# A change to a kernel

A Trainium2 kernel in Tile. Each change is traced through the code before it is run; then its result is given, and at the end why.

## The reference

~~~python
import numpy as np
import jax
import jax.numpy as jnp
def _softmax(x, axis=-1):
    return jax.nn.softmax(x, axis=axis)
def _gelu(x):
    return jax.nn.gelu(x, approximate=True)
def _silu(x):
    return jax.nn.silu(x)
def _sigmoid(x):
    return jax.nn.sigmoid(x)
def _layernorm(x, axis=-1, eps=1e-5):
    m = jnp.mean(x, axis=axis, keepdims=True)
    v = jnp.var(x, axis=axis, keepdims=True)
    return (x - m) / jnp.sqrt(v + eps)
def _scatter_add(tgt, idx, src, axis=0):
    return tgt.at[idx].add(src)
def _segment_sum(src, seg, n):
    return jax.ops.segment_sum(src, seg, n)
kernel_name = 'mk_conv_preact_d2_conv_nchw256_f8a961'
def setup_inputs(seed: int = 0):
    np.random.seed(seed)
    _w = jnp.asarray
    def _rec_inputs():
        import jax
        import jax.numpy as jnp
        _gk = jax.random.key(seed)
        x = -0.0002928 + 1 * jax.random.normal(jax.random.fold_in(_gk, 1), (4, 256, 64, 64), jnp.float32)
        return x
    x = _rec_inputs()
    def _L0_conv_setup():
        import jax, jax.numpy as jnp
        import numpy as np
        from jax import lax
        NUM_HEADS = 8
        HEAD_DIM = 32
        DIM = NUM_HEADS * HEAD_DIM
        SR = 2
        B, H, W = (4, 64, 64)
        key = jax.random.key(seed)
        ks = jax.random.split(key, 6)
        x = jax.random.normal(ks[0], (B, DIM, H, W), dtype=jnp.float32)
        Wq = jax.random.normal(ks[1], (DIM, DIM), dtype=jnp.float32) * (1.0 / np.sqrt(DIM))
        Wk = jax.random.normal(ks[2], (DIM, DIM, SR, SR), dtype=jnp.float32) * (1.0 / np.sqrt(DIM * SR * SR))
        Wv = jax.random.normal(ks[3], (DIM, DIM, SR, SR), dtype=jnp.float32) * (1.0 / np.sqrt(DIM * SR * SR))
        rel_h = jax.random.normal(ks[4], (1, NUM_HEADS, HEAD_DIM, 1, H // SR), dtype=jnp.float32)
        rel_w = jax.random.normal(ks[5], (1, NUM_HEADS, HEAD_DIM, W // SR, 1), dtype=jnp.float32)
        return {'x': x, 'Wq': Wq, 'Wk': Wk, 'Wv': Wv, 'rel_h': rel_h, 'rel_w': rel_w}
    _L0_conv_all = _L0_conv_setup()
    _L0_conv_in = {k: v for k, v in _L0_conv_all.items() if k in ('Wq', 'Wk', 'Wv', 'rel_h', 'rel_w', )}
    del _L0_conv_all
    def _L1_conv_setup():
        import jax, jax.numpy as jnp
        import numpy as np
        from jax import lax
        DIM = 256
        NUM_HEADS = 8
        AREA = 4
        HEAD_DIM = DIM // NUM_HEADS
        def _conv1x1(x, w, b):
            return jnp.einsum('bchw,oc->bohw', x, w) + b[None, :, None, None]
        def _dwconv7(x, w, b):
            y = lax.conv_general_dilated(x, w, window_strides=(1, 1), padding=[(3, 3), (3, 3)], dimension_numbers=('NCHW', 'OIHW', 'NCHW'), feature_group_count=x.shape[1])
            return y + b[None, :, None, None]
        key = jax.random.key(seed)
        ks = jax.random.split(key, 7)
        B, C, H, W = (4, DIM, 64, 64)
        x = jax.random.normal(ks[0], (B, C, H, W), dtype=jnp.float32)
        s = 0.02
        w_qkv = jax.random.normal(ks[1], (3 * C, C), dtype=jnp.float32) * s
        b_qkv = jnp.zeros((3 * C,), dtype=jnp.float32)
        w_pe = jax.random.normal(ks[2], (C, 1, 7, 7), dtype=jnp.float32) * s
        b_pe = jnp.zeros((C,), dtype=jnp.float32)
        w_proj = jax.random.normal(ks[3], (C, C), dtype=jnp.float32) * s
        b_proj = jnp.zeros((C,), dtype=jnp.float32)
        return {'x': x, 'w_qkv': w_qkv, 'b_qkv': b_qkv, 'w_pe': w_pe, 'b_pe': b_pe, 'w_proj': w_proj, 'b_proj': b_proj}
    _L1_conv_all = _L1_conv_setup()
    _L1_conv_in = {k: v for k, v in _L1_conv_all.items() if k in ('w_qkv', 'b_qkv', 'w_pe', 'b_pe', 'w_proj', 'b_proj', )}
    del _L1_conv_all
    return {
        "x": x,
        "L0_conv_Wq": _L0_conv_in["Wq"],
        "L0_conv_Wk": _L0_conv_in["Wk"],
        "L0_conv_Wv": _L0_conv_in["Wv"],
        "L0_conv_rel_h": _L0_conv_in["rel_h"],
        "L0_conv_rel_w": _L0_conv_in["rel_w"],
        "L1_conv_w_qkv": _L1_conv_in["w_qkv"],
        "L1_conv_b_qkv": _L1_conv_in["b_qkv"],
        "L1_conv_w_pe": _L1_conv_in["w_pe"],
        "L1_conv_b_pe": _L1_conv_in["b_pe"],
        "L1_conv_w_proj": _L1_conv_in["w_proj"],
        "L1_conv_b_proj": _L1_conv_in["b_proj"],
    }
def reference(x, L0_conv_Wq, L0_conv_Wk, L0_conv_Wv, L0_conv_rel_h, L0_conv_rel_w, L1_conv_w_qkv, L1_conv_b_qkv, L1_conv_w_pe, L1_conv_b_pe, L1_conv_w_proj, L1_conv_b_proj):
    import jax
    import jax.numpy as jnp
    def _L0_conv_ref(x, Wq, Wk, Wv, rel_h, rel_w):
        import jax, jax.numpy as jnp
        import numpy as np
        from jax import lax
        NUM_HEADS = 8
        HEAD_DIM = 32
        DIM = NUM_HEADS * HEAD_DIM
        SR = 2
        B, H, W = (4, 64, 64)
        b, c, h, w = x.shape
        nh, hd = (NUM_HEADS, HEAD_DIM)
        scale = hd ** (-0.5)
        dn = ('NCHW', 'OIHW', 'NCHW')
        q = jnp.einsum('oc,bchw->bohw', Wq, x).reshape(b, nh, hd, h * w)
        k = lax.conv_general_dilated(x, Wk, window_strides=(SR, SR), padding='VALID', dimension_numbers=dn).reshape(b, nh, hd, -1)
        v = lax.conv_general_dilated(x, Wv, window_strides=(SR, SR), padding='VALID', dimension_numbers=dn).reshape(b, nh, hd, -1)
        attn = jnp.einsum('bhdn,bhdm->bhnm', q, k)
        pos = (rel_h + rel_w).reshape(nh, hd, -1)
        attn = attn + jnp.einsum('bhdn,hdm->bhnm', q, pos)
        attn = jax.nn.softmax(attn * scale, axis=-1)
        out = jnp.einsum('bhdm,bhnm->bhdn', v, attn).reshape(b, c, h, w)
        return out
    def _L1_conv_ref(x, w_qkv, b_qkv, w_pe, b_pe, w_proj, b_proj):
        import jax, jax.numpy as jnp
        import numpy as np
        from jax import lax
        DIM = 256
        NUM_HEADS = 8
        AREA = 4
        HEAD_DIM = DIM // NUM_HEADS
        def _conv1x1(x, w, b):
            return jnp.einsum('bchw,oc->bohw', x, w) + b[None, :, None, None]
        def _dwconv7(x, w, b):
            y = lax.conv_general_dilated(x, w, window_strides=(1, 1), padding=[(3, 3), (3, 3)], dimension_numbers=('NCHW', 'OIHW', 'NCHW'), feature_group_count=x.shape[1])
            return y + b[None, :, None, None]
        B, C, H, W = x.shape
        N = H * W
        nh, hd, area = (NUM_HEADS, HEAD_DIM, AREA)
        Na = N // area
        Ba = B * area
        qkv = _conv1x1(x, w_qkv, b_qkv)
        qkv = qkv.reshape(B, 3 * C, N).transpose(0, 2, 1)
        qkv = qkv.reshape(Ba, Na, nh, 3, hd)
        q = qkv[:, :, :, 0, :]
        k = qkv[:, :, :, 1, :]
        v = qkv[:, :, :, 2, :]
        scale = jnp.asarray(hd, x.dtype) ** (-0.5)
        attn = jnp.einsum('bihd,bjhd->bhij', q, k) * scale
        attn = jax.nn.softmax(attn, axis=-1)
        out = jnp.einsum('bhij,bjhd->bihd', attn, v)
        out = out.reshape(B, N, C)
        v_full = v.reshape(B, N, C)
        out = out.reshape(B, H, W, C).transpose(0, 3, 1, 2)
        v_full = v_full.reshape(B, H, W, C).transpose(0, 3, 1, 2)
        out = out + _dwconv7(v_full, w_pe, b_pe)
        return _conv1x1(out, w_proj, b_proj)
    def _gn(v, G=32, eps=1e-5):
        B_, C_, H_, W_ = v.shape
        g = v.reshape(B_, G, C_ // G, H_, W_)
        m = jnp.mean(g, axis=(2, 3, 4), keepdims=True)
        s = jnp.var(g, axis=(2, 3, 4), keepdims=True)
        return ((g - m) / jnp.sqrt(s + eps)).reshape(v.shape)
    def _ln_c(v, eps=1e-6):
        m = jnp.mean(v, axis=1, keepdims=True)
        s = jnp.var(v, axis=1, keepdims=True)
        return (v - m) / jnp.sqrt(s + eps)
    def _ln_t(v, eps=1e-5):
        m = jnp.mean(v, axis=-1, keepdims=True)
        s = jnp.var(v, axis=-1, keepdims=True)
        return (v - m) / jnp.sqrt(s + eps)
    def _to_tokens(v):
        B_, C_, H_, W_ = v.shape
        return v.reshape(B_, C_, H_ * W_).transpose(0, 2, 1)
    def _from_tokens(t, like):
        B_, C_, H_, W_ = like.shape
        return t.transpose(0, 2, 1).reshape(B_, C_, H_, W_)
    x = x + _L0_conv_ref(_gn(x), L0_conv_Wq, L0_conv_Wk, L0_conv_Wv, L0_conv_rel_h, L0_conv_rel_w)
    x = x + _L1_conv_ref(_gn(x), L1_conv_w_qkv, L1_conv_b_qkv, L1_conv_w_pe, L1_conv_b_pe, L1_conv_w_proj, L1_conv_b_proj)
    return x
~~~

## The kernel

This version passes the check below. Parts that the changes do not touch are left out, as marked.

~~~python
from collections import deque
from contextlib import ExitStack
import concourse.bass as bass
import concourse.tile as tile
from concourse import mybir
from concourse.masks import make_identity
from concourse._compat import with_exitstack
FP = mybir.dt.float32
I32 = mybir.dt.int32
AF = mybir.ActivationFunctionType
ALU = mybir.AluOpType
AX = mybir.AxisListType
P = 128
B, C, HH, WW = 4, 256, 64, 64
N = HH * WW
# ... lines 16 to 18 left out
TA = N // NAREA
RA = HH // NAREA
MK = 1024
NKT = MK // P
CH = 512
NCH = N // CH
# ... lines 25 to 30 left out
TY, TX, NY, XT, NP, TC = 16, 2, 4, WW // 2 + 4, 88, 8
# ... lines 32 to 38 left out
BLOCKS = [("A", b) for b in range(B)] + [("B", b) for b in range(B)]
UNITS = 2 * NCH
PHASES = -(-2 * len(BLOCKS) * UNITS * NKT // 3)
# ... lines 42 to 59 left out
):
# ... lines 61 to 129 left out
    turn = [0]
    def ps_pair(name):
        turn[0] += 1
        return ps_banks(turn[0] % 3, name)
    def ps_side(name):
        if now[0] < 0:
            return ps_pair(name)[:, 0, :]
        return psum.tile([P, CH], FP, tag="side", name=name, bufs=1)
    plan = {}
    def at(g, j, f):
        g, j = g + int(j // NKT), int(j % NKT)
# ... lines 141 to 151 stand in the diff
        next(side[0][1], None)
        if side[0][0] == 0:
            side.popleft()
    def need(made, key):
        while key not in made:
            advance()
# ... lines 158 to 163 stand in the diff
        else:
            quick.append(f)
    stats, norms = {}, {}
    def stats_of(key):
        if key not in stats:
            stats[key] = pool.tile([P, CT, NCH, 6], FP, tag="st", name=f"st_{key[0]}{key[1]}", bufs=2)
        return stats[key]
    def plan_norm(key, g, j):
        name = f"{key[0]}{key[1]}"
        made = {}
        def aggregate():
# ... lines 175 to 178 left out
            for t in range(CT):
                V.bn_aggr(out=mv[:, t, :], in_=stats[key][:, t].rearrange("p c s -> p (c s)"))
# ... lines 181 to 188 left out
        def variances():
# ... lines 190 to 192 left out
            norm = pool.tile([P, 2, CT], FP, tag="norm", name=f"norm_{name}", bufs=8)
            shift, rstd = norm[:, 0, :], norm[:, 1, :]
# ... lines 195 to 197 left out
            norms[key] = shift, rstd
# ... lines 199 to 201 left out
    def normalize(key, dst, src, t, by_vector=False):
        while key not in norms:
            while begun():
                advance()
            quick.popleft()()
        shift, rstd = norms[key]
# ... lines 208 to 213 left out
    def k_tile(key):
        return pool.tile([P, 2, MK], FP, tag="k", name="k_" + "_".join(map(str, key)), bufs=2)
    def v_tile(key):
        return pool.tile([P, NKT, C], FP, tag="v", name="v_" + "_".join(map(str, key)), bufs=2)
# ... lines 218 to 231 left out
    def score_product(out, s, h, cols):
        g, j = divmod(s, NKT)
        rows, unit = slice(HD * h, HD * h + HD), units[g]
# ... lines 235 to 237 left out
    def scores(f):
# ... lines 239 to 246 left out
        if half is not None:
# ... lines 248 to 254 left out
        if half is not None:
# ... lines 256 to 259 left out
        def exp_full(n):
            g, j = divmod(full, NKT)
# ... lines 262 to 267 left out
        def exp_half():
            if half is None:
                return
            (g, j), u = divmod(half[0], NKT), half[1]
# ... lines 272 to 278 left out
    def weighted(s, av, u=None):
        g, j = divmod(s, NKT)
        unit, v = units[g], units[g][3]()
        for h in range(4):
            if u is None:
# ... lines 284 to 287 left out
            T.matmul(
                out, lhsT=v[:, j, unit[0] * P + HD * h : unit[0] * P + HD * h + HD], rhs=rhs,
                start=(j == 0 and not u), stop=(j == NKT - 1), skip_group_check=True,
            )
    def add_up(s, n):
        g = s // NKT
# ... lines 294 to 296 left out
    def divisors(g, *extra):
        dens[g] = ps_side("den") if g < len(units) - 1 else ps_pair("den")[:, 0, :]
        acc = accs.pop(g)
        sets = [lambda h: acc[:, 2 * (h % 2) + h // 2, :]] + [lambda h: made_p[s, h % 2][:, h // 2, :] for s in extra]
        for n, p in enumerate(sets):
# ... lines 302 to 306 left out
    def divide(g, unit):
        if g == len(units) - 1:
            rb = pool.tile([P, CH], FP, tag="p", name="rb", bufs=PB)
            V.reciprocal(rb, dens[g])
            V.tensor_mul(unit[4]()[:, unit[0], :], avs.pop(g), rb)
            spare.extend((dens.pop(g), rb))
# ... lines 313 to 316 left out
        S.copy(den_sb, dens.pop(g))
        G.dma_start(rows, den_sb[0:P:HD, :])
        G.dma_start(few[:, 0, :], rows.rearrange("h (q n) -> (h q) n", n=CH // HD))
        made = {}
        def reciprocals():
            rb = made["rb"] = pool.tile([P, CH], FP, tag="rb", name="rb", bufs=1)
            recs = dram.tile([4, CH], FP, tag="recs", name=f"recs_{g}", bufs=4)
            V.reciprocal(few[:, 1, :], few[:, 0, :])
            V.tensor_reduce(sums[:, :, g], few, AX.X, ALU.add)
            G.dma_start(recs.rearrange("h (q n) -> (h q) n", n=CH // HD), few[:, 1, :])
            for h in range(4):
                G.dma_start(rb[HD * h : HD * h + HD, :], recs[h : h + 1, :].to_broadcast([HD, CH]))
# ... lines 329 to 335 stand in the diff
        return atts[key]
    def plan_a(b, u, prep):
        key = ("A", b)
        early = prep - (5 if b else 0)
        areas = {}
        seen = {}
        def look(c):
            seen[c] = first[c] if b == 0 else load_chunk(b, c, "xs")
        def add_stats(c):
            for t in range(CT):
                V.bn_stats(out=stats_of(key)[:, t, c, :], in_=seen[c][:, t, :])
        taps = {}
        def load(a):
            areas[a] = [first[2 * a + half] if b == 0 else load_chunk(b, 2 * a + half, "xa") for half in range(2)]
        def make_taps(a, n):
            t, i, half = n // 4, n // 2 % 2, n % 2
            if n == 0:
                h = pool.tile([P, CT, TA], FP, tag="h", name=f"taps_{b}_{a}", bufs=3)
                taps[a] = h.rearrange("p t (u w n) -> p t u w n", u=2, w=2)
            normalize(
                key,
                taps[a][:, t, i, :, P * half : P * half + P].rearrange("p w (i j) -> p w i j", j=32),
                areas[a][half].rearrange("p t (i u j w) -> p t u w i j", u=2, w=2, j=32)[:, t, i], t,
                b == 0 and a == 0 and half == 1,
            )
            if n == 7:
                areas.pop(a)
# ... lines 363 to 368 stand in the diff
                product(
                    ps, lhsT=wk0_sb[:, t, 2 * i + w, qd * P : (qd + 1) * P], rhs=taps[a][:, t, i, w],
                    start=(n == 0), stop=(n == 7),
                )
                if n % 2 and n < 7:
                    yield
            S.copy(k[:, qd, a * 256 : (a + 1) * 256], ps)
            if a == NAREA - 1:
                rows = k[:, qd, :].rearrange("p (i j) -> p i j", j=32)
                V.tensor_add(rows, rows, relh_sb[:, qd : qd + 1, :].to_broadcast([P, 32, 32]))
                V.tensor_add(rows, rows, relw_sb[:, qd, :].unsqueeze(2).to_broadcast([P, 32, 32]))
                if qd == 1:
                    ks[key] = k
# ... lines 382 to 387 stand in the diff
                product(
                    ps, lhsT=taps[a][:, t, i, w, m * P : (m + 1) * P], rhs=wv0_sb[:, t, 2 * i + w, :],
                    start=(n == 0), stop=(n == 7),
                )
                if n % 2 and n < 7:
                    yield
            S.copy(v[:, 2 * a + m, :], ps)
            if a == NAREA - 1 and m == 1:
                vs[key] = v
        for c in range(NCH):
            at(early + c // 2, 4 * (c % 2), lambda c=c: look(c))
            at(early + c // 2, 4 * (c % 2) + 3, lambda c=c: add_stats(c))
        plan_norm(key, early + 4 if b != 1 else 0, 1)
        for a in range(NAREA):
# ... lines 402 to 408 stand in the diff
        xcs, hqs, made_q = {}, {}, {}
        def fetch(c):
            hqs[c] = load_chunk(b, c, "hq")
# ... lines 412 to 417 stand in the diff
            for t in range(CT):
                product(
                    ps, lhsT=wq0_sb[:, t, qd * P : (qd + 1) * P], rhs=hq[:, t, :], start=(t == 0), stop=(t == CT - 1)
                )
                if t == 0:
                    yield
            S.copy(made_q[c][:, qd, :], ps)
            if qd == 1:
                qs["A", b, c] = made_q.pop(c)
                hqs.pop(c)
        def load_residual(c):
            xcs[c] = load_chunk(b, c, "xc")
        def add_residual(c):
            V.tensor_add(xcs[c], xcs[c], atts["A", b, c])
        def store_chunk(c):
            xc = xcs.pop(c)
            for t in range(CT):
                V.bn_stats(out=stats_of(("B", b))[:, t, c, :], in_=xc[:, t, :])
            nc.sync.dma_start(xmid[b][c], xc)
        for c in range(NCH):
# ... lines 438 to 444 stand in the diff
            at(g + 4, 2, lambda c=c: store_chunk(c))
        return [
            (
                n % 2,
                lambda n=n: need(qs, ("A", b, n // 2))[:, n % 2, :],
                lambda: need(ks, key),
                lambda: need(vs, key),
                lambda n=n: att_of(("A", b, n // 2)),
            )
            for n in range(UNITS)
        ]
    def plan_b(b, u):
        key = ("B", b)
        hs = {}
        def load(a):
            hs[a] = pool.tile([P, CT, TA], FP, tag="h", name=f"h1_{b}_{a}", bufs=3)
            for half in range(2):
                nc.sync.dma_start(hs[a][:, :, half * CH : (half + 1) * CH], xmid[b][2 * a + half])
        def norm(a, t):
# ... lines 464 to 469 stand in the diff
            for t in range(CT):
                product(
                    ps, lhsT=wqkv_sb[:, t, 1, qd * P : (qd + 1) * P],
                    rhs=hs[a][:, t, half * CH : (half + 1) * CH], start=(t == 0), stop=(t == CT - 1),
                )
                if t == 0:
                    yield
            S.activation(
                k[:, qd, :].rearrange("p (r f t x) -> p t r f x", r=4, f=TX, t=4)[:, 2 * half : 2 * half + 2],
                ps.rearrange("p (t r x f) -> p t r f x", t=2, r=4, f=TX), AF.Identity, bias=bqkv_sb[:, 1, qd : qd + 1],
            )
            if qd == 1 and half == 1:
                ks["B", b, a] = k
        def load_v(a, n):
            vcs[a, n] = pool.tile([P, 2, 4 * TX, XT], FP, tag="vc", name=f"vc_{b}_{a}_{n}", bufs=4)
            nc.sync.dma_start(vcs[a, n], vala[b][a][:, :, 2 * n : 2 * n + 2].rearrange("t c h f x -> (t c) h f x"))
        def make_v(a, n):
            if n == 0:
                kvs["v"] = v_tile(("B", b, a))
            v, vc = kvs["v"], vcs.pop((a, n))
            V.transpose(
                out=v[:, :, 2 * n * HD : 2 * (n + 1) * HD].rearrange("p j (h x) -> p h j x", h=2),
                in_=vc[:, :, :, 1 : 1 + WW // TX],
            )
# ... lines 494 to 499 stand in the diff
            for t in range(CT):
                product(
                    ps, lhsT=wqkv_sb[:, t, 0, qd * P : (qd + 1) * P],
                    rhs=hs[c // 2][:, t, (c % 2) * CH : (c % 2 + 1) * CH],
                    start=(t == 0), stop=(t == CT - 1),
                )
                if t == 0:
                    yield
            S.activation(q[:, qd, :], ps, AF.Identity, bias=bqkv_sb[:, 0, qd : qd + 1])
            if qd == 1:
                qs["B", b, c] = q
        for a in range(NAREA):
# ... lines 512 to 518 stand in the diff
                at(g - 3, 1 + 2 * n, lambda a=a, n=n: load_v(a, n))
                at(g - 2, 1 + 2 * n, lambda a=a, n=n: make_v(a, n))
        for c in range(NCH):
            at(u + 2 * c - 2, 4, lambda c=c: soon_tasks([(2, make_q, c, qd) for qd in range(2)]))
        rest, made_x = {}, {}
        def load_residual(c):
            made_x[c] = chunk_tile(f"xm_{b}_{c}")
            nc.sync.dma_start(made_x[c], xmid[b][c])
        def load_rest(c, t):
            if t == 0:
                rest[c] = chunk_tile(f"cv_{b}_{c}")
            cv = rest[c]
            for y in range(c * RC, (c + 1) * RC):
                n, r = y // TY, TY - 1 - y % TY
                nc.sync.dma_start(
                    cv[:, t, :].rearrange("p (f r x) -> p r f x", f=TX, r=RC)[:, y - c * RC],
                    conv[b][t * P : (t + 1) * P, r * TX : (r + 1) * TX, n, :],
                )
        def by_column(a):
            return a.rearrange("p (f q) -> p q f", f=TX)
        def add_conv(c, ts=range(CT)):
            cv, att = rest[c], atts["B", b, c]
            for t in ts:
                V.scalar_tensor_tensor(
# ... lines 543 to 545 left out
        def project(c, to):
# ... lines 547 to 556 left out
            if to == 1:
                rest.pop(c)
                nc.sync.dma_start(ov[b][:, :, c * CH : (c + 1) * CH], made_x.pop(c))
        def project_last(c):
            cv, xm, ps = rest[c], made_x[c], [ps_pair("ops")[:, 0, :] for _ in range(CT)]
            for t in range(CT):
                if t == CT - 1:
                    divide(len(units) - 1, units[-1])
                    add_conv(c, [t])
                    for n in range(2):
                        V.tensor_reduce(sums[:, n, len(units) - 1 :], spare[n], AX.X, ALU.add)
# ... lines 568 to 572 left out
            within = pool.tile([P, 2 * len(units)], FP, tag="p", name="within", bufs=PB)
# ... lines 574 to 598 left out
        return [
            (
                n % 2,
                lambda n=n: need(qs, ("B", b, n // 2))[:, n % 2, :],
                lambda n=n: need(ks, ("B", b, n // 4)),
                lambda n=n: need(vs, ("B", b, n // 4)),
# ... lines 605 to 608 left out
    def plan_zeros(g):
# ... lines 610 to 621 left out
        def taps():
# ... lines 623 to 630 left out
        def matrices(k, dcs):
            if k not in made:
                made[k] = pool.tile([NP, 2, TY, TX * TC], FP, tag="band", name=f"made_{k}", bufs=2)
            band = made[k]
            for dc in dcs:
                p = NP // 2 * (dc // 2 % 2) + dc % 2
                nc.sync.dma_start(
                    band[p : p + 2 * (TY + 6) - 1 : 2, dc // 4],
                    bass.AP(
                        tensor=bands.tensor, offset=bands.offset + (k * BY * BX + TX + 5 - dc) * TC,
                        ap=[[BX * TC, TY + 6], [BX * TC, TY], [1, TX * TC]],
                    ),
                )
            if TX + 5 in dcs:
                nc.sync.dma_start(mats[k], made.pop(k))
        at(g, 0, zeros)
        at(g, 4, taps)
# ... lines 648 to 654 stand in the diff
            made["h"] = chunk_tile(f"hv_{b}_{c}")
            nc.sync.dma_start(made["h"], xmid[b][c])
        def norm(t):
# ... lines 658 to 665 stand in the diff
                product(
                    ps, lhsT=wqkv_sb[:, tt, 2, t * P : (t + 1) * P], rhs=h[:, tt, :],
                    start=(tt == 0), stop=(tt == CT - 1),
                )
                if tt == 0:
                    yield
            S.activation(
                vout[:, :, :, 1 : 1 + WW // TX], ps.rearrange("p (r x f) -> p r f x", r=RC, f=TX), AF.Identity,
                bias=bqkv_sb[:, 2, t : t + 1],
            )
            for n in range(2):
                nc.sync.dma_start(
                    vala[b][c // 2][2 * (c % 2) + n, :, 4 * t : 4 * t + 4].rearrange("c h f x -> h c (f x)"),
                    vout[:, 4 * n : 4 * n + 4].rearrange("p r f x -> p (r f x)"),
                )
            out = vout.rearrange("p r f x -> p r (f x)")
            for f in range(TX):
                at_row = (1 - f) * (XT - 1)
                nc.sync.dma_start(
                    vals[b][HALO + c * RC : HALO + (c + 1) * RC, f, t * P : (t + 1) * P, :].rearrange("r p x -> p r x"),
                    out[:, :, at_row : at_row + XT],
                )
            if t == CT - 1:
                stored[b, c] = True
# ... lines 690 to 698 stand in the diff
        if not shares:
            return
        b, k = shares[0]
        for c in range(NCH):
            if must:
                need(stored, (b, c))
            elif (b, c) not in stored:
                return
        shares.popleft()
        row, size = C * XT, TC * XT
        if b and (b * (C // TC) + k) % 3 == 2:
            place = const.tile([P, 2 * CT * 4 * C], FP, tag="wkv", name=f"share_{b}_{k}")
            n = 2 * NY * size
            xs = place[:NP, :n].rearrange("p (h y c x) -> p h y c x", h=2, y=NY, c=TC)
            band = place[:NP, n : n + 2 * TY * TX * TC].rearrange("p (h y m) -> p h y m", h=2, y=TY)
# ... lines 714 to 720 stand in the diff
            nc.sync.dma_start(
                xs[p : p + NP // 2, a // 2].rearrange("p y c x -> p y (c x)")[:, :, : size - 3],
                bass.AP(
                    tensor=vals[b].tensor, offset=vals[b].offset + k * size + a,
                    ap=[[row, NP // 2], [TY * TX * row, NY], [1, size - 3]],
                ),
            )
    def convolve(b, n):
# ... lines 729 to 735 stand in the diff
                        T.matmul(
                            ps[HD * m : HD * m + HD, (2 * k + i) * size : (2 * k + i + 1) * size].rearrange(
                                "p (y x) -> p y x", y=NY
                            ),
                            lhsT=band[:, half].rearrange("p y (x c) -> p (y x) c", c=TC)[:, :, 4 * i + m],
                            rhs=xs[:, half, :, 4 * i + m, : WW // TX], start=(half == 0), stop=(half == 1),
                        )
            if k == 0:
                load_share(False)
                yield
        out = pool.tile([P, 4, size], FP, tag="cout", name=f"cout_{b}_{n}", bufs=2)
        S.copy(out.rearrange("p i y -> p (i y)"), ps)
        nc.sync.dma_start(
            conv[b][16 * n : 16 * n + 16].rearrange("(i c) m y x -> (c m) i (y x)", i=4), out
        )
        load_share(False)
        yield
    def plan_conv(b, n, start):
        when = int(start * NKT)
# ... lines 755 to 761 stand in the diff
        if layer == "A":
            units += plan_a(b, u, u - UNITS)
            plan_norm(("B", b), u + UNITS + 2, 3)
        else:
            units += plan_b(b, u)
    plan_zeros(2)
    for b in range(B):
        for c in range(NCH):
            plan_values(b, c, (18.4, 46, 55, 80)[b] + (1.7, 0.8, 1.2, 1.6)[b] * c)
        for n in range(C // 16):
            plan_conv(b, n, (33, 54.5, 67.5, 96.5)[b] + (0.85, 0.75, 0.95, 0.95)[b] * n)
    def do(g, j):
        for f in plan.pop((g, j), []):
            f()
    for g, j in sorted(k for k in plan if k[0] < 0):
        do(g, j)
        while side:
            advance()
    engines = mybir.EngineType
    ctx.enter_context(
        tc.manual_schedule(engines={engines.PE, engines.Activation, engines.DVE, engines.Pool, engines.SP})
    )
    final = len(units) - 1
    av_of, weights_left, sums_left, opened = {}, {}, {}, set()
    to_add, to_divide = deque(), deque()
    def accumulate(s, u):
        g = s // NKT
        if g not in weights_left:
            av_of[g] = psum.tile([P, CH], FP, tag="av", name="av", bufs=1)
            weights_left[g] = 2 * NKT
        weighted(s, av_of[g], u)
        weights_left[g] -= 2 if u is None else 1
        if weights_left[g] <= 2 * (NKT - 1):
            opened.add(g)
    def evict(g):
        if weights_left[g] == 0 and g in av_of:
            avs[g] = pool.tile([P, CH], FP, tag="av", name="av_sb", bufs=2)
            S.copy(avs[g], av_of.pop(g))
    def add_ready():
        for _ in range(len(to_add)):
            s, n = to_add.popleft()
            g = s // NKT
            if s % NKT and g not in opened:
                to_add.append((s, n))
                continue
            if s % NKT and s != last - 1:
                add_up(s, n)
            sums_left[g] = sums_left.get(g, 2 * NKT) - 1
# ... lines 810 to 816 stand in the diff
        return done
    def boundary(parts):
# ... lines 819 to 826 stand in the diff
            full, half = parts_of(f)
            mine = sorted(([half] if half else []) + [(full, None)], key=lambda b: b[0])
        due = bool(to_divide)
        exps[0]()
        add_ready()
        due = bool(to_divide) if f >= PHASES else due
        exps[1]()
        cut = boundary(before)
        for s, u in before[:cut]:
            accumulate(s, u)
# ... lines 837 to 843 stand in the diff
            if g < final:
                divide(g, units[g])
            waiting = 0
        elif cut or waiting > 4 or due or f >= PHASES:
            side_parts(4 if waiting > 8 else 2)
        elif boundary(mine):
            side_parts(1 if begun() else 2 if waiting >= 4 else 0)
        else:
            side_parts(1)
        for s, u in before[cut:]:
            accumulate(s, u)
        add_ready()
        if f >= PHASES:
            side_parts(2)
        if before:
            evict(before[-1][0] // NKT)
        if quick and not begun():
            quick.popleft()()
# ... lines 862 to 867 stand in the diff
class PairUnit:
    def __init__(self, group, qd, s):
        self.group, self.qd, self.s = group, qd, s
@with_exitstack
def general_path(
    ctx: ExitStack,
    tc: tile.TileContext,
    x: bass.AP,
    wq0: bass.AP,
    wk0: bass.AP,
    wv0: bass.AP,
# ... lines 879 to 887 left out
):
# ... lines 889 to 895 left out
    def load_x(b):
        tiles = []
        for a in range(NAREA):
            xt = pool.tile([P, CT, TA], FP, tag="x", name=f"x_{a}", bufs=5)
            nc.sync.dma_start(xt, xv[bass.ds(b, 1)].rearrange("o p t n -> p (o t) n")[:, :, a * TA : (a + 1) * TA])
            tiles.append(xt)
# ... lines 902 to 998 left out
    def v_tile(name):
        v = pool.tile([P, NKT, NH // 2, 3, HD], FP, tag="v", name=name, bufs=2)
        for kt in range(NKT):
# ... lines 1002 to 1005 left out
    def spread_heads(tiles, cols, ps, bias):
        for i in range(4):
            dst = tiles[i % 2][64 * (i // 2) : 64 * (i // 2) + 32, cols]
            rows = slice(32 * i, 32 * i + 32)
            if bias is None:
# ... lines 1011 to 1057 left out
    def weighted(u, av, kt, p):
        for i in range(2):
            T.matmul(
                av[64 * i : 64 * i + 64, :], lhsT=u.v[:, kt, 2 * u.qd + i, u.s : u.s + 2, :],
                rhs=p[:, i, :], start=(kt == 0), stop=(kt == NKT - 1),
# ... lines 1063 to 1071 left out
    def attend(groups, side):
        units = [PairUnit(g, g % 2, s) for g in range(len(groups)) for s in range(2)]
# ... lines 1074 to 1076 left out
        open_unit(units[0])
        for n in range(8):
            max_item(units[0], n)
        max_join(units[0])
        max_rows(units[0])
        for ui, u in enumerate(units):
            nx = units[ui + 1] if ui + 1 < len(units) else None
            u.v, u.att = u.v_of(), u.att_of()
            av = psum.tile([P, CH], FP, tag="av", name="av", bufs=1)
            todo = side.get(ui, [])
            done = 0
            before = None
            for j in range(NKT):
                p = probs(u, j)
                if nx is not None:
# ... lines 1092 to 1099 left out
                if before is not None:
                    weighted(u, av, j - 1, before)
                before = p
                upto = (len(todo) * (j + 1)) // NKT
                for f in todo[done:upto]:
                    f()
                done = upto
            weighted(u, av, NKT - 1, before)
# ... lines 1108 to 1110 left out
    def layer0(b, xs):
        st = stats_tile(f"st0")
        for a in range(NAREA):
            for half in range(2):
                add_stats(st, xs[a], a, half)
# ... lines 1116 to 1118 left out
        for a in range(NAREA):
            h = pool.tile([P, CT, RP * WW], FP, tag="h", name=f"h_0kv_{a}", bufs=2)
            taps = h[:, :, :TA].rearrange("p t (u w n) -> p t u w n", u=2, w=2)
            pixels = xs[a].rearrange("p t (i u j w) -> p t u w i j", u=2, w=2, j=32)
            for t in range(CT):
                for u in range(2):
                    V.tensor_scalar(
                        taps[:, t, u].rearrange("p w (i j) -> p w i j", j=32), pixels[:, t, u],
                        mean[:, t : t + 1], rstd[:, t : t + 1], ALU.subtract, ALU.mult,
                    )
            for qd in range(2):
                ps = ps_any(f"k0ps_{a}_{qd}", True)[:, :256]
                for n in range(8):
                    t, u, w = n // 4, n // 2 % 2, n % 2
                    T.matmul(
                        ps, lhsT=wk0_sb[:, t, 2 * u + w, qd * P : (qd + 1) * P],
                        rhs=taps[:, t, u, w], start=(n == 0), stop=(n == 7),
# ... lines 1136 to 1146 left out
            for m in range(2):
                ps = ps_any(f"v0ps_{a}_{m}", True)[:, :C]
                for n in range(8):
                    t, u, w = n // 4, n // 2 % 2, n % 2
                    T.matmul(
                        ps, lhsT=taps[:, t, u, w, m * P : (m + 1) * P],
# ... lines 1153 to 1156 left out
        hs, qs, atts = {}, {}, {}
        def make_h(a):
            hs[a] = normed(xs, mean, rstd, a * RA, (a + 1) * RA, f"0_{a}")
        def make_q(g, wide=False):
            c, qd = g // 2, g % 2
            qs[g] = pair_tiles("q", CH, 4, f"q0_{g}")
            project_heads(
                qs[g], slice(0, CH), wq0_sb[:, :, qd * P : (qd + 1) * P], hs[c // 2],
# ... lines 1165 to 1170 left out
        def add_residual(c):
            a, half = c // 2, c % 2
            xc = xs[a][:, :, half * CH : (half + 1) * CH]
            G.tensor_tensor(xc, xc, atts[c], ALU.add)
        def finish(c):
            add_stats(st1, xs[c // 2], c // 2, c % 2)
# ... lines 1177 to 1180 left out
        side = {u: [] for u in range(2 * ngroups)}
        for a in range(1, NAREA):
            side[8 * a - 4].append(lambda a=a: make_h(a))
        for g in range(1, ngroups):
            side[2 * g - 2].append(lambda g=g: make_q(g))
        for c in range(7):
            side[4 * c + 4].append(lambda c=c: add_residual(c))
            side[4 * c + 5].append(lambda c=c: finish(c))
        make_h(0)
        make_q(0, True)
        attend(groups, side)
# ... lines 1192 to 1194 left out
    def layer1(b, xs, st):
        mean, rstd = group_stats(st, f"1")
        hs, qs, ks, vs, atts, pads, accs = {}, {}, {}, {}, {}, {}, {}
        def rows_of(a):
            return max(0, a * RA - HALO), min(HH, (a + 1) * RA + HALO)
        def make_h(a):
            hs[a] = normed(xs, mean, rstd, *rows_of(a), f"1_{a}")
# ... lines 1202 to 1204 left out
        def make_q(g, wide=False):
            a, half, qd = g // 4, g // 2 % 2, g % 2
            qs[g] = pair_tiles("q", CH, 4, f"q1_{g}")
            project_heads(
                qs[g], slice(0, CH), wqkv_sb[:, :, 0, qd * P : (qd + 1) * P], hs[a],
                own(a, half * CH, CH), bqkv_sb[:, 0, qd : qd + 1], f"q1ps_{g}", wide,
            )
        def make_k(a, qd, half, wide=False):
            if half == 0:
                ks[a, qd] = k_tiles(f"k1_{a}_{qd}")
            project_heads(
                ks[a, qd], slice(half * CH, (half + 1) * CH), wqkv_sb[:, :, 1, qd * P : (qd + 1) * P],
                hs[a], own(a, half * CH, CH), bqkv_sb[:, 1, qd : qd + 1],
                f"k1ps_{a}_{qd}_{half}", wide,
            )
        def make_v(a, m, wide=False):
# ... lines 1221 to 1223 left out
            for n in range(2):
                for t in range(CT):
                    T.matmul(
                        ps[:, n * C : (n + 1) * C], lhsT=hs[a][:, t, own(a, (2 * m + n) * P, P)],
# ... lines 1228 to 1234 left out
        def make_pad(a, t):
# ... lines 1236 to 1239 left out
            for lo in range(r0, r1, 8):
# ... lines 1241 to 1243 left out
                for tt in range(CT):
                    T.matmul(
                        ps[:, :n], lhsT=wqkv_sb[:, tt, 2, t * P : (t + 1) * P],
                        rhs=hs[a][:, tt, (lo - r0) * WW : (hi - r0) * WW],
# ... lines 1248 to 1275 left out
        def finish(a, half):
# ... lines 1277 to 1281 left out
            for to in range(CT):
# ... lines 1283 to 1288 left out
                V.scalar_tensor_tensor(
                    o[:, to, :], ps, bproj_sb[:, to : to + 1], xs[a][:, to, cols], ALU.add, ALU.add
# ... lines 1291 to 1301 left out
        side = {u: [] for u in range(2 * ngroups)}
        for a in range(NAREA):
            u0 = 8 * a
            if a > 0:
                side[u0 - 4].append(lambda a=a: make_h(a))
                for half in range(2):
                    side[u0 - 3].append(lambda a=a, half=half: make_k(a, 0, half))
                for m in range(4):
                    side[u0 - 2 + m // 2].append(lambda a=a, m=m: make_v(a, m))
                for half in range(2):
                    side[u0 - 1 + half].append(lambda a=a, half=half: finish(a - 1, half))
            for half in range(2):
                side[u0].append(lambda a=a, half=half: make_k(a, 1, half))
        for g in range(1, ngroups):
            side[2 * g - 2].append(lambda g=g: make_q(g))
        for a in range(NAREA):
            u0 = 8 * a
            for t in range(CT):
                side[u0 + 1].append(lambda a=a, t=t: make_pad(a, t))
            for n in range(49):
                side[u0 + 2 + n // 10].append(lambda a=a, n=n: tap(a, n))
# ... lines 1323 to 1328 left out
        attend(groups, side)
        for half in range(2):
            finish(NAREA - 1, half)
    with tc.For_i(0, B, 1) as b:
        xs = load_x(b)
        layer1(b, xs, layer0(b, xs))
def two_attention_layers(tc: tile.TileContext, *args: bass.AP):
    nc = tc.nc
    with tc.tile_pool(name="verdict", bufs=1) as pool:
        bad = pool.tile([1, 1], I32, name="bad")
        direct_path(tc, *args, bad)
# ... lines 1340 to 1342 left out
        with tc.If(count > 0):
            general_path(tc, *args)
# ... lines 1345 to 1347 left out
):
# ... lines 1349 to 1367 left out
    args = [
        nc.dram_tensor(f"in_{k}", v.shape, mybir.dt.from_np(v.dtype), kind="ExternalInput").ap()
        for k, v in given.items()
    ]
    args.append(nc.dram_tensor("out_0", (B, C, N), FP, kind="ExternalOutput").ap())
    with tile.TileContext(nc) as tc:
        two_attention_layers(tc, *args)
    r = run_bass_kernel_spmd(nc, [{f"in_{k}": v for k, v in given.items()}], core_ids=[0])
    return np.asarray(r.results[0]["out_0"]).reshape(B, C, HH, WW)
~~~

## The check

Each version is built for the chip and then run in the instruction-level simulator with its race detector on. The run must end, and the outputs must be finite and agree with the reference within bounds. A version can fail by a data race, a semaphore race, a deadlock, NaN or inf, wrong values, a read of memory that it has not written, or a refusal by the build. The simulator fills memory that was never written with NaN and refuses most reads of bytes that still belong to an earlier tile. Tile gives a tile its slot at its first write; tiles of one tag take their slots in the order in which the code first writes them, while other ready work may be reordered; a deadlock over slots is found when the kernel is built.

## Change 1, to the kernel above

~~~diff
--- before.py
+++ after.py
@@ -141,11 +141,25 @@
         plan.setdefault((g, j), []).append(f)
     side, quick = deque(), deque()
     now, last = [-1], len(BLOCKS) * UNITS * NKT
-    def task(parts, f, *args):
-        side.append([parts, f(*args), False])
+    phase = [0]
+    def task(parts, f, *args, ready=None):
+        side.append([parts, f(*args), False, ready])
+    def choose():
+        if begun():
+            return
+        for n, (_, _, _, ready) in enumerate(side):
+            if ready is None or ready():
+                side.rotate(-n)
+                mine = side.popleft()
+                side.rotate(n)
+                side.appendleft(mine)
+                return True
+        return False
+    def waiting_parts():
+        return sum(parts for parts, _, started, ready in side if started or ready is None or ready())
     def soon_tasks(tasks):
         for n, (parts, f, *args) in enumerate(tasks):
-            side.insert((1 if side and side[0][2] else 0) + n, [parts, f(*args), False])
+            side.insert((1 if side and side[0][2] else 0) + n, [parts, f(*args), False, None])
     def advance():
         side[0][0] -= 1
         side[0][2] = True
@@ -158,6 +172,15 @@
         return made[key]
     def begun():
         return bool(side) and side[0][2]
+    norms_left = deque()
+    def later(token, f):
+        if now[0] < 0:
+            f()
+        else:
+            norms_left.append((token, f))
+    def settle(token):
+        while any(t == token for t, _ in norms_left):
+            norms_left.popleft()[1]()
     def soon(f):
         if now[0] < 0:
             f()
@@ -329,7 +352,7 @@
         def multiply():
             V.tensor_mul(unit[4]()[:, unit[0], :], avs.pop(g), made["rb"])
         at(*((g + 2, 0) if g < len(units) - 2 else (g + 1, 6)), reciprocals)
-        at(*((g + 3, 0) if g < len(units) - 3 else (g + 2, 6) if g < len(units) - 2 else (g + 2, 0)), multiply)
+        at(g + 2, 6 if g < len(units) - 2 else 0, multiply)
     def att_of(key):
         if key not in atts:
             atts[key] = pool.tile([P, CT, CH], FP, tag="att", name="att_" + "_".join(map(str, key)), bufs=1)
@@ -363,6 +386,7 @@
         def make_k(a, qd):
             if "k" not in taps:
                 taps["k"] = k_tile(key)
+            settle(("taps", b, a))
             k, ps = taps["k"], ps_side(f"k0ps_{b}_{a}_{qd}")[:, :256]
             for n in range(8):
                 t, i, w = n // 4, n // 2 % 2, n % 2
@@ -382,6 +406,7 @@
         def make_v(a, m):
             if "v" not in taps:
                 taps["v"] = v_tile(key)
+            settle(("taps", b, a))
             v, ps = taps["v"], ps_side(f"v0ps_{b}_{a}_{m}")[:, :C]
             for n in range(8):
                 t, i, w = n // 4, n // 2 % 2, n % 2
@@ -402,7 +427,7 @@
             g = prep + (2 + 3.4 * a if b else 6 + 2.2 * a)
             at(0, int(NKT * (g - 1.6)), lambda a=a: load(a))
             for n in range(8):
-                at(0, int(NKT * (g - 1.1)) + n, lambda a=a, n=n: make_taps(a, n))
+                at(0, int(NKT * (g - 1.1)) + n, lambda a=a, n=n: later(("taps", b, a), lambda: make_taps(a, n)))
             for n in range(2):
                 at(0, int(NKT * (g + 0.6 * n)), lambda a=a, n=n: task(4, make_k, a, n))
                 at(0, int(NKT * (g + 0.6 * n + 1.2)), lambda a=a, n=n: task(4, make_v, a, n))
@@ -412,6 +437,7 @@
         def norm_chunk(c, t):
             normalize(key, hqs[c][:, t, :], hqs[c][:, t, :], t)
         def make_q(c, qd):
+            settle(("hq", b, c))
             if qd == 0:
                 made_q[c] = pool.tile([P, 2, CH], FP, tag="q", name=f"q0_{b}_{c}", bufs=2)
             hq, ps = hqs[c], ps_side(f"q0ps_{b}_{c}_{qd}")
@@ -438,7 +464,7 @@
             g = u + 2 * c
             at(g - 3, 4, lambda c=c: fetch(c))
             for t in range(CT):
-                at(g - 2, 1 + 2 * t, lambda c=c, t=t: norm_chunk(c, t))
+                at(g - 2, 1 + 2 * t, lambda c=c, t=t: later(("hq", b, c), lambda: norm_chunk(c, t)))
             at(g - 2, 4, lambda c=c: soon_tasks([(2, make_q, c, qd) for qd in range(2)]))
             at(g + 3, 0, lambda c=c: load_residual(c))
             at(g + 4, 1, lambda c=c: add_residual(c))
@@ -464,6 +490,7 @@
             normalize(key, hs[a][:, t, :], hs[a][:, t, :], t)
         kvs, vcs = {}, {}
         def make_k(a, qd, half):
+            settle(("hs", b, a))
             if qd == 0 and half == 0:
                 kvs["k"] = k_tile(("B", b, a))
             k, ps = kvs["k"], ps_side(f"k1ps_{b}_{a}_{qd}_{half}")
@@ -494,6 +521,7 @@
             if n == 3:
                 vs["B", b, a] = v
         def make_q(c, qd):
+            settle(("hs", b, c // 2))
             if qd == 0:
                 kvs["q"] = pool.tile([P, 2, CH], FP, tag="q", name=f"q1_{b}_{c}", bufs=2)
             q, ps = kvs["q"], ps_side(f"q1ps_{b}_{c}_{qd}")
@@ -512,7 +540,7 @@
             g = u + 4 * a
             at(g - 6, 3, lambda a=a: load(a))
             for t in range(CT):
-                at(g - 5, 2 + 3 * t, lambda a=a, t=t: norm(a, t))
+                at(g - 5, 2 + 3 * t, lambda a=a, t=t: later(("hs", b, a), lambda: norm(a, t)))
             for n in range(4):
                 at(g - 4, 1 + 4 * n, lambda a=a, n=n: task(2, make_k, a, n // 2, n % 2))
             for n in range(4):
@@ -648,7 +676,7 @@
         for k in range(C // TC):
             for n in range(TX + 6):
                 at(g + 1, 6 * k + n, lambda k=k, n=n: matrices(k, [n]))
-    stored = {}
+    stored, written = {}, [-9, -9]
     def plan_values(b, c, start):
         made = {}
         def load():
@@ -658,8 +686,10 @@
             normalize(("B", b), made["h"][:, t, :], made["h"][:, t, :], t)
         def values(t):
             vout = pool.tile([P, RC, TX, XT], FP, tag="vout", name=f"vout_{b}_{c}_{t}", bufs=2)
+            written.append(phase[0])
             V.memset(vout[:, :, :, 0], 0.0)
             V.memset(vout[:, :, :, 1 + WW // TX :], 0.0)
+            settle(("hv", b, c))
             h = made["h"]
             ps = ps_side(f"vals_ps_{b}_{c}_{t}")
             for tt in range(CT):
@@ -690,9 +720,9 @@
         when = int(start * NKT)
         at(0, when - 3, load)
         for t in range(CT):
-            at(0, when + 5 + t, lambda t=t: norm(t))
+            at(0, when + 5 + t, lambda t=t: later(("hv", b, c), lambda: norm(t)))
         for t in range(CT):
-            at(0, when + 7, lambda t=t: task(2, values, t))
+            at(0, when + 7, lambda t=t: task(2, values, t, ready=lambda: written[-2] + 4 <= phase[0]))
     loaded = {}
     shares = deque((b, k) for b in range(B) for k in range(C // TC))
     def load_share(must):
@@ -714,7 +744,7 @@
         else:
             band = pool.tile([NP, 2, TY, TX * TC], FP, tag="band", name=f"band_{b}_{k}", bufs=2)
             xs = pool.tile([NP, 2, NY, TC, XT], FP, tag="rows", name=f"rows_{b}_{k}", bufs=2)
-        loaded[b, k] = band, xs
+        loaded[b, k] = band, xs, phase[0]
         nc.sync.dma_start(band, mats[k])
         for a in range(4):
             p = NP // 2 * (a % 2)
@@ -729,7 +759,7 @@
         size = NY * WW // TX
         ps = ps_side(f"conv_ps_{b}_{n}")
         for k in range(2):
-            band, xs = loaded.pop((b, 2 * n + k))
+            band, xs, _ = loaded.pop((b, 2 * n + k))
             for i in range(2):
                 for half in range(2):
                     for m in range(4):
@@ -755,7 +785,9 @@
         room = 3 if b else 2
         for _ in range(room if n == 0 else 0):
             at(0, when - 8, lambda: len(loaded) < room and load_share(True))
-        at(0, when, lambda: task(2, convolve, b, n))
+        def ready():
+            return all(k in loaded and loaded[k][2] + 4 <= phase[0] for k in ((b, 2 * n), (b, 2 * n + 1)))
+        at(0, when, lambda: task(2, convolve, b, n, ready=ready))
     units = []
     for i, (layer, b) in enumerate(BLOCKS):
         u = i * UNITS
@@ -810,7 +842,9 @@
             if sums_left[g] == 0:
                 to_divide.append(g)
     def side_parts(budget):
-        mine, done = side[0] if side else None, 0
+        if not choose() and not begun():
+            return 0
+        mine, done = side[0], 0
         while done < budget and side and side[0] is mine:
             advance()
             done += 1
@@ -819,8 +853,8 @@
         return next((n for n in range(1, len(parts)) if parts[n][0] // NKT != parts[0][0] // NKT), 0)
     f = step = 0
     before = []
-    while f < PHASES or before or plan or side or quick or to_add or to_divide:
-        now[0] = step
+    while f < PHASES or before or plan or side or quick or norms_left or to_add or to_divide:
+        now[0], phase[0] = step, f
         exps = scores(f) if f < PHASES else [lambda: None] * 3
         mine = []
         if f < PHASES:
@@ -837,7 +871,7 @@
         if cut:
             evict(before[0][0] // NKT)
         exps[2]()
-        waiting = sum(n for n, *_ in side)
+        waiting = waiting_parts()
         if due and not begun():
             g = to_divide.popleft()
             divisors(g, *([last - 1] if g == final else []))
@@ -862,6 +896,8 @@
         while step < -(-3 * (f + 1) // 2):
             do(*divmod(step, NKT))
             step += 1
+        if norms_left:
+            norms_left.popleft()[1]()
         before = mine
         to_add.extend((s, n) for s, u in mine for n in ((0, 1) if u is None else (2 + u,)))
         f += 1
~~~

### Trace

1. The diff, hunk by hunk.
- Hunk 1: `side` entries gain a fourth field `ready`; `choose`, `waiting_parts` and `phase` are new.
- Hunk 2: `norms_left`, `later` and `settle` are new.
- Hunk 3: `multiply` moves from (g+3, 0) to (g+2, 6) for most units; it touches `rb` (bufs=1), the SBUF `av` (bufs=2) and `att` (bufs=1).
- Next hunks: `make_taps`, `norm_chunk` and the two `norm` functions go through `later`. `make_k`, `make_v`, `make_q` and `values` call `settle` (tag `h` and chunk tiles).
- Then `written` throttles `values` (`vout`, bufs=2), and `loaded` holds a third item that throttles `convolve` (`band`, `rows`).
- Last: `side_parts` chooses, and the main loop drains `norms_left`, one per phase. No shape, bank or semaphore is edited.

2. Does `choose` keep the queue intact? With entries [X, Y, Z] and Y the first ready, n=1. `rotate(-1)` gives [Y, Z, X], `popleft` takes Y, `rotate(1)` gives [X, Z], and `appendleft` gives [Y, X, Z]. The iteration ends by `return True`, so the mutated deque is not iterated again. With a begun task, `choose` returns None and `begun()` holds, so `side_parts` continues that same generator. Two generators never interleave, so the single `side` PSUM slot keeps its order of matmuls, then `S.copy`.

3. Do all producers and unpackers of entries agree? `task` and `soon_tasks` both append four fields; `waiting_parts` and `choose` unpack four; `advance` indexes 0, 1 and 2. `loaded` is written as a triple and popped as `band, xs, _`; `ready` reads index 2. They agree.

4. Late binding of names. `lambda a=a, n=n: later(("taps", b, a), lambda: make_taps(a, n))`: the inner lambda closes over the outer lambda's own a and n. `norm_chunk` and both `norm` forms follow the same pattern; in the `hv` form b and c are parameters of the planning function. `ready` in `plan_conv` closes over b and n of that call. None reads a loop's final value.

5. Can a product read data not yet normalized? Taps are queued at steps int(8(g-1.1)) to that plus 7. For b=1, a=0, g=2 this is 7..14, and `make_k` is queued at 16. `hq`: norms at (g-2, 1) and (g-2, 3), tasks at (g-2, 4). B layer: norms at (g-5, 2) and (g-5, 5), first `make_k` at (g-4, 1), first `make_q` later still. `values`: norms at when+5 and when+6, task at when+7. Every norm is in `norms_left` before its consumer is queued, and `settle` pops from the front until no entry has the token. In `make_k` it stands before `taps[a]` is read, and in `values` before `h = made["h"]`. Each write thus precedes its read in code, and Tile makes the dependency. Before the loop `now[0] < 0` makes `later` run at once.

6. `settle` runs inside a generator. Would `normalize` then re-enter it through `while begun(): advance()`? Only if the key is missing from `norms`. First users: A b=1 at step 7 (aggregate at 1); A b=2 at 135 (aggregate at 15*8+1=121); B b=0 at 152 (aggregate at 18*8+3=147). The main loop pops one norm per phase of 1.5 steps. Before 152, b=2's taps end at 142 and b=1's `hq` norms come at 145 and 147. A tap burst gains eight entries in 5.3 phases, a backlog of about three, gone by 152. So the first norm of B b=0 is popped at the top level, where `normalize` may advance and pop `quick`. Only then does the `values` task at 154 follow. B b=1 aggregates at step 275 and starts `values` at 368. No re-entry appears.

7. Can `convolve` stay unready for ever, so that `while ... side` never ends? For b=0, two shares are loaded at when-8 with `must` true, which forces `stored`. Each `convolve` pops two and calls `load_share(False)` twice; inside one b these succeed, since all `stored[b, c]` exist. By n=15 the calls reach (b+1, 0) and return if it is unstored; the `room` calls at when-8 of b+1 then load it. The bad case is a full `loaded` at that moment with `values` of b+1 unfinished. The closest is b=2: last `values` queued at about 8*63.4+7=514, room calls at 532, twelve phases later. The `written` throttle permits two `values` per four phases against a supply of two per 6.4 phases. It closes.

8. Does the load throttle push results past their readers? For b=0, a period of 4 to 5 phases meets a spacing of 0.85*5.33=4.5, so the creep over 16 tasks is under two units: about 47.5, against B layer use from 64. For b=1 the spacing is 4.0 with a third share in hand; even two or three units late is before 80. For b=3 the spacing is 5.07, ending near 111, while the first consumer's att exists no earlier than about 114; the exact step of `load_rest` is left out. `vala` for b=3 is needed at 109 and written by about 92.

9. Forced advances: `need` advances `side[0]` without asking `ready`. Could that pop an absent share? The `convolve` tasks keep their relative order, since a later one is never ready before an earlier one, and within a batch each leaves the next one's shares loaded. `values` forced early only waits on `vout` slots, whose stores are already emitted. No KeyError is seen.

10. The `multiply` move. `reciprocals` at (g+2, 0) emits the `rb` DMAs before (g+2, 6), and the next `rb` comes at (g+3, 0), so bufs=1 gets easier. `avs[g]` is evicted before that. `att` has one slot: chunk c+1's first write is now (g+4, 6) with g=u+2c. Chunk c's last A-layer reader is `add_residual` at (g+4, 1), and its second half is written at (g+3, 6). It closes for layer A. For B the step of `add_conv` is left out; a read after (g+4, 6) would leave DVE waiting on its own later instruction. The printed lines do not show one.

11. Chunk slots: `hv` tiles live a few phases longer only when `values` is held back, and step 7 shows that supply stays slower than the throttle. The bufs of `chunk_tile` are left out.

12. Termination: `norms_left` is in the loop condition and drains one per phase; `phase[0] = f` keeps rising after PHASES, so age-based `ready` turns true. `side_parts` returns 0 when nothing is ready, without touching `side[0]`.

13. Weighing: no certain fault. The riskiest new access is the earlier first write of `att` by `multiply`, closed for layer A by `at(g + 4, 1, lambda c=c: add_residual(c))` and open only in unseen B lines, where it would be a deadlock. The next risk is delayed normalization, closed by each `settle`. The forecast is a pass.

Verdict before the run: it passes the check (chance of passing: 77 in 100).

### Result

The version produced NaN or inf.

~~~text
NonfiniteError: conv_3_125 has 1024 nan elements, 12.5%
~~~

## Trying a fix

The message names `conv_3_125`, 1024 nan elements, 12.5%, hence 8192 elements in all. One DMA of `load_rest` reads 128 channels x `TX` = 2 x 32 = 8192. One `convolve` stores 16 channels, and 16 x 2 x 32 = 1024. So one of the eight results of batch 3 in that half had not been stored when the read was issued. The change set this off with `ready=ready` on the `convolve` task: `choose` passes over it until both shares are four phases old, and `waiting_parts` leaves it out of the budget. `load_rest` keeps its fixed step, likely close to the last store. A repair must put each store before its reader in the code. A guard in `load_rest` does that and keeps the throttle.

~~~diff
--- before.py
+++ after.py
@@ -554,4 +554,6 @@
             nc.sync.dma_start(made_x[c], xmid[b][c])
         def load_rest(c, t):
+            for n in range(t * (P // 16), (t + 1) * (P // 16)):
+                need(convolved, (b, n))
             if t == 0:
                 rest[c] = chunk_tile(f"cv_{b}_{c}")
@@ -724,5 +726,5 @@
         for t in range(CT):
             at(0, when + 7, lambda t=t: task(2, values, t, ready=lambda: written[-2] + 4 <= phase[0]))
-    loaded = {}
+    loaded, convolved = {}, {}
     shares = deque((b, k) for b in range(B) for k in range(C // TC))
     def load_share(must):
@@ -779,4 +781,5 @@
             conv[b][16 * n : 16 * n + 16].rearrange("(i c) m y x -> (c m) i (y x)", i=4), out
         )
+        convolved[b, n] = True
         load_share(False)
         yield
~~~

Every read of `conv` now follows the eight stores of its half, so Tile sees a written source. `need` finishes queued tasks in order and ignores `ready`, which costs waiting only; within a batch each `convolve` still leaves the shares of the next loaded. The version before the change had stored all results by these steps, so the tasks are queued by then. Left open are a call of `load_rest` from inside a side task and a slot order upset by forced tasks. The guard should hold. Chance of passing: 82 in 100.

The patched version passed the check.

The run confirms that a missing store before `load_rest` was the fault and that the guard cures it; nothing was run on a chip. The lines that place `load_rest` are left out, so its step, and how late the missing store came, cannot be computed from the printed code; the sizes in the message and the passing run carry the case. The throttle stays, but where the guard has to act, it gives up the four-phase wait and finishes the tasks queued ahead. `load_v` reads `vala` with no `need(stored, ...)` of its own either; for b=3 the printed times leave it a wide margin, and the `must` call at when-8 of `plan_conv` forces `stored` before it.

## Why change 1 failed

Tile orders accesses as the code writes them, so a store emitted later is only held behind the read. Before the change the queue was ungated and only `soon_tasks` went ahead of queued tasks, so the fixed times kept the order: the last task is queued at 96.5+0.95·15 = 110.75, and layer B of b=3 starts at unit 112. A chip would read stale DRAM and return wrong values (not run).

The trace in hindsight. Step 8 went wrong. It found b=3 "ending near 111" and set it against the first consumer's att, "no earlier than about 114". The first reader of `conv` is the prefetch `load_rest`, which needs no att. The step allowed creep for b=0 and b=1 but none for b=3, which has 1.25 units between its last queued task and unit 112. `stored` guards `vals` through `need`; `conv` had no such record until the patched version.

Step 13 carried this on: it named the earlier write of `att` as the riskiest access and did not weigh the reads of `conv`.

Step 7 also misjudged its closest case. For b=1 the last `values` is queued at int(51.6·8)+7 = 419 and the room calls come at 428, six phases later rather than twelve. Its supply is two per 0.8·8/1.5 = 4.27 phases, not 6.4. `loaded` is not full by then (the last `convolve` of b=0 is queued at 366), so the `must` call is made and forces `stored`, and that conclusion survives.

To carry over. When a change lets queued producers be held back or overtaken, list every reader placed by a fixed step, prefetches of DRAM included, and find what puts the producer before it in the code: a line that forces it, or a bound on the delay that still holds with the gates in place.
